# A change to a kernel

A Trainium2 kernel in raw Bass. Each change is traced through the code before it is run; then its result is given, and at the end why.

## The inputs

From the reference program:

~~~python
kernel_name = 'mk_gps_d1_gnn_r16_3d0857'
~~~

The reference program's inputs, by name, type and shape:

~~~text
x: float32 [3125, 256]
src: int32 [100000]
dst: int32 [100000]
edge_attr_3: float32 [100000, 3]
L0_gnn_W1: float32 [256, 259]
L0_gnn_b1: float32 [256]
L0_gnn_W2: float32 [256, 512]
L0_mix_Wq: float32 [4, 256, 256]
L0_mix_Wk: float32 [4, 256, 256]
L0_mix_Wv: float32 [4, 256, 256]
L0_mix_Wo: float32 [4, 256, 256]
L0_mix_bo: float32 [4, 256]
L0_mix_ln1_g: float32 [4, 256]
L0_mix_ln1_b: float32 [4, 256]
L0_mix_W1: float32 [4, 256, 1024]
L0_mix_b1: float32 [4, 1024]
L0_mix_W2: float32 [4, 1024, 256]
L0_mix_b2: float32 [4, 256]
L0_mix_ln2_g: float32 [4, 256]
L0_mix_ln2_b: float32 [4, 256]
L0_ffn_gate_w: float32 [256, 16]
L0_ffn_gate_b: float32 [16]
L0_ffn_w1: float32 [16, 256, 512]
L0_ffn_b1: float32 [16, 512]
L0_ffn_w2: float32 [16, 512, 256]
L0_ffn_b2: float32 [16, 256]
L0_ffn_gamma: float32 [256]
L0_ffn_beta: float32 [256]
~~~

## The kernel

This version passes the check below. Parts that the changes do not touch are left out, as marked.

~~~python
import concourse.bass as bass
from concourse import mybir
from contextlib import ExitStack
INPUTS = ['x', 'src', 'dst', 'edge_attr_3', 'L0_gnn_W1', 'L0_gnn_b1', 'L0_gnn_W2',
          'L0_mix_Wq', 'L0_mix_Wk', 'L0_mix_Wv', 'L0_mix_Wo', 'L0_mix_bo', 'L0_mix_ln1_g', 'L0_mix_ln1_b',
          'L0_mix_W1', 'L0_mix_b1', 'L0_mix_W2', 'L0_mix_b2', 'L0_mix_ln2_g', 'L0_mix_ln2_b',
          'L0_ffn_gate_w', 'L0_ffn_gate_b', 'L0_ffn_w1', 'L0_ffn_b1', 'L0_ffn_w2', 'L0_ffn_b2',
          'L0_ffn_gamma', 'L0_ffn_beta']
def build(nc, x, src, dst, edge_attr, gnn_W1, gnn_b1, gnn_W2,
          Wq, Wk, Wv, Wo, bo, ln1_g, ln1_b, W1, b1, W2, b2, ln2_g, ln2_b,
          gate_w, gate_b, ew1, eb1, ew2, eb2, gamma, beta, out):
    f32, f32r, bf16, i32 = mybir.dt.float32, mybir.dt.float32r, mybir.dt.bfloat16, mybir.dt.int32
    ALU, ACT, AX = mybir.AluOpType, mybir.ActivationFunctionType, mybir.AxisListType
    ds = bass.ds
    N, D = x.shape
    T = 125
    NT = N // T
    GT = 5
    NG = NT // GT
    KD = D // 128
    L = Wq.shape[0]
    H, DH = 8, D // 8
    FF = W1.shape[2]
    NF = FF // 128
    SCALE = DH ** -0.25
# ... lines 26 to 29 left out
    ET = 125
    ST = 4
    SE = ST * ET
    NS = E // SE
    EP = 100
    EC = NS // EP
    NPAIR = NS + NT - 1
# ... lines 37 to 42 left out
    NE, F = ew1.shape[0], ew1.shape[2]
    NFE = F // 128
    SL = 128
    SPLIT = ((0, 112), (112, T))
    MT = (2 * N + NE * (SL - 1)) // SL
# ... lines 48 to 52 left out
    attr_d = dram("attr_d", (NPAIR, ST * 9, ET), bf16)
    brow_d = dram("brow_d", (L, 3, D), bf16)
    erow_d = dram("erow_d", (NE, 3, D), bf16)
    zn_d = dram("zn_d", (N, D), f32)
    nT_d = dram("nT_d", (NG, 128, KD * (GT * T + 1)), f32)
    y_d = [dram(f"y{i}_d", (N + SL, D), f32) for i in range(2)]
    with ExitStack() as ctx:
        def sb(name, shape, dt=f32):
            return ctx.enter_context(nc.sbuf_tensor(name, shape, dt))
# ... lines 62 to 66 left out
        def sem(name):
            return ctx.enter_context(nc.semaphore(name))
        X = sb("X", [T, NT * D])
        agg = sb("agg", [T, NT * D])
        ident = sb("ident", [128, 128])
        identb = sb("identb", [128, 128], bf16)
        ones = sb("ones", [128, 128])
        onesb = sb("onesb", [128, 128], bf16)
# ... lines 75 to 92 stand in the diff
        TTW = GT * T + 1
        TT = sb("TT", [128, KD, TTW])
        TTQ = sb("TTQ", [128, KD, TTW])
        TTQ_flat = TTQ[:, :, :].rearrange("p k n -> p (k n)")
        xT_all = TTQ_flat[:, 0:2 * KD * 128].rearrange("p (i k n) -> p i k n", i=2, n=128)
        QT = sb("QT", [128, KD, GT * T])
# ... lines 99 to 105 stand in the diff
        std5 = sb("std5", [T, GT])
        mvA = sb("mvA", [T, NT, 2])
        stdA = sb("stdA", [T, NT])
        rstd_t = sb("rstd_t", [T, NT])
        shift_t = sb("shift_t", [T, NT])
        st5b = sb("st5b", [T, GT, 6])
        mv5b = sb("mv5b", [T, GT, 2])
# ... lines 113 to 119 stand in the diff
        pm = sb("pm", [128, KD])
        nb = sb("nb", [128, 2, KD])
        cdiff = sb("cdiff", [128, 2, KD])
        corr = sb("corr", [128, 2, 2, KD])
        rk = sb("rk", [128, KD])
# ... lines 125 to 131 stand in the diff
        inv_row = over("inv_row", [T, 2, NT, SL], bf16)
        G = sb("G", [ET, PG * ST, D])
        z = sb("z", [ET, 2, 2 * D])
        zr = sb("zr", [ET, PG, 2, 2 * D], f32r)
        router = over("router", [T, NT * NE * 4 + NE + 2 * GT * NE], f32)
        zl = sb("zl", [ET, 2, 2 * D], f32r)
        onehot = sb("onehot", [ET, PG, ST, T], f32r)
        aT = sb("aT", [128, PG, ET], bf16)
# ... lines 140 to 145 left out
        tile_i = sb("tile_i", [PQ, EC], i32)
# ... lines 147 to 150 left out
        rounds_i = sb("rounds_i", [1, 1], i32)
# ... lines 152 to 155 left out
        SC = hid[:, :, :].rearrange("p f n -> p (f n)")
        dst_tiles = eT[0:EP, :, :].rearrange("p k n -> p (k n)")[:, 0:EC * SE].bitcast(i32)
# ... lines 158 to 197 left out
        gam_s = sb("gam_s", [128, D])
# ... lines 199 to 203 left out
        at_i, row_i = (sb(n, [T, 2 * NT], i32) for n in ("at_i", "row_i"))
        at_b, row_b = (sb(n, [T, 2 * NT], bf16) for n in ("at_b", "row_b"))
        slot_t = sb("slot_t", [SL, MT])
        slot_tok = sb("slot_tok", [SL, MT], i32)
        slot_row = sb("slot_row", [SL, MT], i32)
        slot_w = sb("slot_w", [SL, MT])
# ... lines 210 to 218 left out
        w1t = sb("w1t", [T, NT])
        w2t = sb("w2t", [T, NT])
        e21 = sb("e21", [T, NT])
        NTE, GTE = NT * NE, GT * NE
        sel12 = router[:, 0:2 * NTE]
        mask, counted = router[:, 2 * NTE:3 * NTE], router[:, 3 * NTE:4 * NTE + NE]
# ... lines 225 to 231 stand in the diff
        te = sb("te", [T, NE])
        ce = sb("ce", [T, NE])
        ste = sb("ste", [T, NE])
        onee = sb("onee", [T, NT])
        ejf = sb("ejf", [1, MT])
        ej_row = sb("ej_row", [1, MT], i32)
        ej_hits, ej_sum, ej_col = sb("ej_hits", [XB, NE]), sb("ej_sum", [XB, 1]), sb("ej_col", [XB, 1], i32)
        te_i, te_s = (sb(n, [T, NE], i32) for n in ("te_i", "te_s"))
# ... lines 240 to 253 stand in the diff
        W2_rows = rows_of(W2_s[:, :, :].rearrange("p f d -> p (f d)"))
        XN_B = (es, W2_rows, es, W2_rows, es)
        X_B = (V_rows, W1_rows, qe, G[:, 0:GT, :], hn)
        YB = ((es, qe), (hn, G[:, 0:GT, :]), (V_rows, W1_rows),
              (rows_of(SC), W2_rows), (rows_of(SC, GT * D), rows_of(SC, 2 * GT * D)))
        chosen = agg[:, 0:NT * MT].bitcast(bf16).rearrange("p (k t m) -> p k t m", k=2, m=MT)
        weighed = agg[:, NT * MT:4 * NT * MT].bitcast(bf16).rearrange("p (k t j m) -> p k t j m", k=2, t=NT, m=MT)
        browf, browr = (M_s[0:L + NE, i, :] for i in range(2))
        PROW = (es, qe)
        x_in = [sem(f"x_in{i}") for i in range(NG)]
        gw_in, par_in, dst_in, br_in, late_in = sem("gw_in"), sem("par_in"), sem("dst_in"), sem("br_in"), sem("late_in")
        consts, cdep, wparts_done, ws_done, wT_T, wT_cp = (sem(n) for n in ("consts", "cdep", "wparts_done", "ws_done", "wT_T", "wT_cp"))
        brp_done, brow_out, brow_z = sem("brp_done"), sem("brow_out"), sem("brow_z")
        bo_in, bo_scaled = sem("bo_in"), sem("bo_scaled")
        pid_done, r_mask = sem("pid_done"), sem("r_mask")
        pstat, paggr, p_mv, pstd, prstd = (sem(n) for n in ("pstat", "paggr", "p_mv", "pstd", "prstd"))
        w4_in = sem("w4_in")
        p_out = [sem(f"p_out{i}") for i in range(2)]
        xn_out, zn_out = sem("xn_out"), sem("zn_out")
        zmade = sem("zmade")
        base_step, bc_ready = sem("base_step"), sem("bc_ready")
        t_step, t_idx, rows_in, t_cast, t_T, t_cp, a_split, rounds_done = (sem(n) for n in (
            "t_step", "t_idx", "rows_in", "t_cast", "t_T", "t_cp", "a_split", "rounds_done"))
        a_out = [sem(f"a_out{i}") for i in range(AB)]
        st_ready, e_done, z_done, r_done, lo_done, oh_done, s_done, acc_done = (sem(n) for n in (
            "st_ready", "e_done", "z_done", "r_done", "lo_done", "oh_done", "s_done", "acc_done"))
        g_in = [sem(f"g_in{i}") for i in range(PG * ST)]
        at_in = [sem(f"at_in{i}") for i in range(PG)]
        settle_pool, settle_pe = (sem(f"settle_{n}") for n in ("pool", "pe"))
        ring_full, ring_act, row_full, row_dve = (sem(n) for n in ("ring_full", "ring_act", "row_full", "row_dve"))
        hn_done = sem("hn_done")
        wA_in, wQ_in, wF_in = sem("wA_in"), sem("wQ_in"), sem("wF_in")
        a_stat, a_aggr, a_mv, a_std, a_rstd = (sem(n) for n in ("a_stat", "a_aggr", "a_mv", "a_std", "a_rstd"))
        a_shift = sem("a_shift")
        b_stat, b_aggr, b_std, b_rstd = (sem(n) for n in ("b_stat", "b_aggr", "b_std", "b_rstd"))
        l_init, k_max, nb_done, cd_done, corr_done = (sem(n) for n in (
            "l_init", "k_max", "nb_done", "cd_done", "corr_done"))
        cn_done, rk_done, key_summed = sem("cn_done"), sem("rk_done"), sem("key_summed")
        nT_out, nT_in = [sem(f"nT_out{i}") for i in range(2)], sem("nT_in")
        q_max, q_exp, q_sum, q_rec, q_norm = (sem(n) for n in ("q_max", "q_exp", "q_sum", "q_rec", "q_norm"))
        edges_done, x_added, zn_made = sem("edges_done"), sem("x_added"), sem("zn_made")
        c_ss, c_nrm, c_rn, c_y, c_stat, c_aggr, c_std, c_rstd = (sem(n) for n in (
            "c_ss", "c_nrm", "c_rn", "c_y", "c_stat", "c_aggr", "c_std", "c_rstd"))
        r_step, r_e21, r_exp, r_rank, r_pos, r_split, r_half = (sem(n) for n in (
# ... lines 298 to 308 stand in the diff
        TT_PIECES = (slice(0, PAD), slice(PAD + 1, TTW))
        def tile(buf, t, n=1):
            return buf[:, ds(t * D, n * D)]
        LNU = 2 * KD
        RP = ((0, 2), (2, 3), (3, 5))
        NRP = len(RP)
# ... lines 315 to 323 left out
        RING_C, ROW_C = RING_A + L * RING_L, ROW_A + L * ROW_L
        RING_E, ROW_E = RING_C + 3 * NRP * NG, ROW_C + (NRP + 1) * NG
        ring_x = [RING_C + 2 * NRP * g + NRP * max(g - 2, 0) for g in range(NG)]
        ring_agg = [u + NRP for u in ring_x]
        ring_z = [ring_agg[g + 2] + NRP if g + 2 < NG else RING_E - NRP * (NG - g) for g in range(NG)]
# ... lines 329 to 391 left out
        def dve_low(ge, s):
            for k in range(2):
                nc.vector.wait_ge(r_done, ge * 2 + (k + 1))
                nc.vector.scalar_tensor_tensor(zl[:, k, :], z[:, k, :], 0.0, zr[:, s, k, :].bitcast(f32), ALU.max, ALU.subtract).then_inc(lo_done, 1)
        def dve_acc(ge, reg):
# ... lines 397 to 399 left out
            nc.vector.tensor_tensor(part, sum_bank[0:T, 0:D], part, ALU.add).then_inc(acc_done, 1)
# ... lines 401 to 407 left out
        def dve_edges(e, ge, group, s, first=False, last=False):
# ... lines 409 to 412 left out
            for k in range(2):
# ... lines 414 to 416 left out
                nc.vector.tensor_tensor(z[:, k, :], edge_bank[k][0:ET, :],
                                        G[:, ST * s + 2 * k:ST * s + 2 * k + 2, :].rearrange("p j d -> p (j d)"),
                                        ALU.add).then_inc(z_done, 1)
# ... lines 420 to 424 left out
        def pool_edges(r):
            def group(e, ge, s):
                nc.gpsimd.tensor_copy(stage[s][:, :], src_T[:, ds(e * (PG * ST), PG * ST)]).then_inc(st_ready, 1)
# ... lines 428 to 430 left out
                for j in range(PG * ST):
# ... lines 432 to 435 left out
                    nc.gpsimd.indirect_dma_start(G[:, j, :], None, P_d[:, :],
                                                 bass.IndirectOffsetOnAxis(ap=stage[s][:, j:j + 1], axis=0)).then_inc(g_in[j], 16)
# ... lines 438 to 440 left out
        def sp_attr(ge, e, s, first=False):
            if not first:
                nc.sync.wait_ge(e_done, ge * 2 - 2)
            nc.sync.dma_start(aT[0:3 * ST * 9, s, :], attr_d[ds(e, 1)].to_broadcast([3, ST * 9, ET])).then_inc(at_in[s], 16)
        def dve_tables_a(r):
# ... lines 446 to 450 left out
            if not isinstance(r, int):
                nc.vector.tensor_scalar(pid[:, :], pid[:, :], float(NPAIR), None, ALU.add).then_inc(pid_done, 1)
                nc.vector.wait_ge(pid_done, r)
            for c in range(EC):
                step(nc.vector.tensor_scalar(junk, cum[:, :], pid[:, c:c + 1], None, ALU.is_le, ALU.add, accum_out=tile_f[:, c:c + 1]))
                step(nc.vector.scalar_tensor_tensor(junk, cum[:, :], pid[:, c:c + 1], dg[:, :], ALU.is_le, ALU.mult,
                                                    accum_out=gsum[:, c:c + 1]))
# ... lines 458 to 461 left out
            nc.vector.tensor_tensor(spread_b, ident[0:PQ, 0:PQ].unsqueeze(1).to_broadcast([PQ, EC, PQ]),
                                    blkc[:, :].unsqueeze(2).to_broadcast([PQ, EC, PQ]), ALU.mult).then_inc(t_cast, 1)
        def dve_tables_b(r):
            nc.vector.wait_ge(rows_in, r * (3 * EC * 16) + 3 * EC * 16)
            nc.vector.tensor_copy(src_rows, src_rows.bitcast(i32)).then_inc(t_cast, 1)
            nc.vector.tensor_tensor(dst_rows.rearrange("p (c e) -> p c e", e=SE),
                                    dst_rows.bitcast(i32).rearrange("p (c e) -> p c e", e=SE),
                                    blk125[:, :].unsqueeze(2).to_broadcast([PQ, EC, SE]), ALU.subtract).then_inc(t_cast, 1)
# ... lines 470 to 543 left out
        def _(sp):
# ... lines 545 to 559 left out
            def load(dst_ap, src_ap, s):
                sp.dma_start(dst_ap, src_ap).then_inc(s, 16)
# ... lines 562 to 597 left out
            sp.dma_start(bo8[:, :], bo.rearrange("l d -> (l d)").unsqueeze(0).to_broadcast([128, L * D])).then_inc(bo_in, 16)
# ... lines 599 to 606 left out
            sp.wait_ge(zmade, 2)
# ... lines 608 to 612 left out
            sp.dma_start(erow_d, bparts[L:L + NE, :, :]).then_inc(eb_out, 16)
            sp.wait_ge(brow_out, 16)
            sp.wait_ge(brow_z, 1)
            for l in range(L):
                sp.dma_start(brow[0:3, l * D:(l + 1) * D], brow_d[l]).then_inc(brow_out, 16)
            sp.dma_start(gw_s[:, :, :], gate_w.rearrange("(k p) e -> p k e", p=128)).then_inc(late_in, 16)
            sp.dma_start(gb_s[:, :], gate_b.unsqueeze(0).to_broadcast([T, NE])).then_inc(late_in, 16)
            sp.dma_start(gam_s[:, :], gamma.unsqueeze(0).to_broadcast([128, D])).then_inc(late_in, 16)
# ... lines 621 to 634 left out
            def load_rows(to, rows, g, done):
                for a, b in SPLIT:
                    sp.dma_start(to[a:b, :, :], rows[g * GT * T:(g + 1) * GT * T, :].rearrange("(t p) d -> p t d", p=T)[a:b]).then_inc(done, 16)
            def load_normalised_T(g):
                sp.dma_start(TTQ_flat, nT_d[g]).then_inc(nT_in, 16)
            for l in range(L):
# ... lines 641 to 643 left out
                for g in range(NG):
# ... lines 645 to 650 left out
                    if g == NG - 2:
                        sp.wait_ge(ring_full, ring_k(l, g) + 4)
# ... lines 653 to 683 left out
            sp.wait_ge(ring_full, ring_p(L - 1, NG - 1) + 2 * NF)
            load_rows(X_B[1], x, 1, x_in[1])
            sp.wait_ge(row_full, ROW_C)
            load_rows(XN_B[1], xn_d, 1, rows_back[1])
            more_rounds(sp, rounds, sp_tables, lambda r: attr_group(r * NEG, 0), lambda e, ge: attr_group(ge, e),
                        lambda r: attr_group(r * NEG + (NEG - 1), NEG - 1))
            load_rows(X_B[2], x, 2, x_in[2])
            load_rows(X_B[4], x, 4, x_in[4])
            sp.wait_ge(ring_full, ring_x[0] + NRP)
            load_rows(XN_B[2], xn_d, 2, rows_back[2])
            sp.wait_ge(edges_done, 1)
            load_rows(X_B[3], x, 3, x_in[3])
            for i in range(2):
                sp.dma_start(y_d[i][N:N + SL, :], gam_s[:, :]).then_inc(y_out, 16)
            sp.wait_ge(ring_full, ring_x[1] + NRP)
            load_rows(XN_B[3], xn_d, 3, rows_back[3])
            sp.wait_ge(ring_full, ring_x[2] + NRP)
            load_rows(XN_B[4], xn_d, 4, rows_back[4])
            def keep_rows(g):
                sp.wait_ge(zn_made, g * GT + GT)
                for a, b in SPLIT:
                    sp.dma_start(zn_d[g * GT * T:(g + 1) * GT * T, :].rearrange("(t p) d -> p t d", p=T)[a:b],
                                 agg[a:b, g * GT * D:(g + 1) * GT * D].rearrange("p (t d) -> p t d", d=D)).then_inc(zn_out, 16)
                for a, b in SPLIT:
                    sp.dma_start(y_d[0][g * GT * T:(g + 1) * GT * T, :].rearrange("(t p) d -> p t d", p=T)[a:b],
                                 agg[a:b, g * GT * D:(g + 1) * GT * D].rearrange("p (t d) -> p t d", d=D)).then_inc(y_out, 16)
            for g in range(NG):
                keep_rows(g)
            def expert_tile(m, s, first=False):
# ... lines 713 to 736 stand in the diff
                    for a, b in SPLIT:
                        sp.dma_start(out[(g * GT + j) * T + a:(g * GT + j) * T + b, :], YB[g][0][a:b, j, :]).then_inc(out_done, 16)
            sp.wait_ge(out_done, NT * 32)
        @block.gpsimd
        def _(pool):
            for t, v in ((ident, 0.0), (identb, 0.0), (headmask, 1.0), (tri, 1.0)):
# ... lines 743 to 745 left out
            pool.memset(epsc[:, :], EPS).then_inc(consts, 1)
# ... lines 747 to 768 left out
            pool.iota(thr2[:, :], [[NPAIR, ROUNDS]], base=0, channel_multiplier=0, allow_small_or_imprecise_dtypes=True).then_inc(consts, 1)
            pool.iota(jt[:, :], [[1, MT]], base=0, channel_multiplier=0, allow_small_or_imprecise_dtypes=True).then_inc(consts, 1)
            pool.iota(pid[:, :], [[PQ, EC]], base=0, channel_multiplier=1, allow_small_or_imprecise_dtypes=True).then_inc(consts, 1)
            pool.memset(brow[:, :], 0.0).then_inc(brow_z, 1)
            pool.memset(aT[:, :, :], 1.0).then_inc(zmade, 1)
            pool.memset(agg[:, :], 0.0).then_inc(consts, 1)
            pool.memset(zeros[:, :], 0.0).then_inc(zmade, 1)
# ... lines 776 to 779 left out
            for q in range(4):
                for j in range(3):
                    for h in range(KD):
# ... lines 783 to 785 left out
                        pool.tensor_copy(WS[:, h, q, 3 * ST * 9 + j:3 * ST * 9 + j + 1], wparts[:, j, h, EA:EA + 1]).then_inc(ws_done, 1)
# ... lines 787 to 791 left out
            def gathers(e):
                for j in range(PG * ST):
                    if j % 2 == 0:
                        pool.wait_ge(z_done, e * (2 * PG) + j // 2 + 1)
                    at = e * PG * ST + j
                    pool.indirect_dma_start(G[:, j, :], None, P_d[:, :],
                                            bass.IndirectOffsetOnAxis(ap=src_T[:, at:at + 1], axis=0)).then_inc(g_in[j], 16)
            rounds = round_count(pool)
            for e in range(NEG):
                gathers(e)
                if e == 0:
                    pool.wait_ge(bo_in, 16)
                    pool.tensor_scalar(bo8[:, :], bo8[:, :], 1.0 / H, None, ALU.mult).then_inc(bo_scaled, 1)
# ... lines 805 to 807 left out
                pool_attr(r)
                pool.wait_ge(t_cp, pool.snap(r * 5 + 5))
                pool.sem_inc(settle_pool, 1)
            more_rounds(pool, rounds, pool_tables, pool_edges, None, lambda r: None)
            for g in range(NG):
                part = tile(X, g * GT, GT).rearrange("p (j d) -> p j d", d=D)
# ... lines 814 to 839 stand in the diff
                add_rows(m)
        @block.scalar
        def _(act):
            act.sem_inc(ring_act, 1)
            def std(to, var, s):
                act.activation(to, var, ACT.Sqrt, bias=epsc[0:T, :]).then_inc(s, 1)
            def features(u, loc, gain, shift, to=TT):
                for pc, (a, b) in enumerate(PC):
                    for k in range(KD):
                        i = KD * pc + k
                        act.wait_ge(ring_full, u + i + 1)
                        act.activation(to[:, k, TT_PIECES[pc]], RING[(loc + i) % 3][:, 0:(b - a) * T], ACT.Identity,
                                       bias=shift(k), scale=gain(k)).then_inc(ring_act, 1)
            def copy_tile(u, loc, to, w, parts=128):
                act.wait_ge(ring_full, u + 1)
                act.activation(to, RING[loc % 3][0:parts, 0:256].rearrange("p (k n) -> p k n", k=KD)[:, :, 0:w], ACT.Copy).then_inc(ring_act, 1)
            act.wait_ge(consts, 20)
            def input_std(g):
                act.wait_ge(p_mv, g + 1)
                std(stdA[:, g * GT:(g + 1) * GT], mvA[:, g * GT:(g + 1) * GT, 1], pstd)
            def deviations(a, b, kept):
                act.wait_ge(a_mv, kept)
                std(stdA[:, a * GT:b * GT], mvA[:, a * GT:b * GT, 1], a_std)
# ... lines 863 to 876 left out
            act.activation(W1T[:, :, :].rearrange("p k d -> p (k d)"), bank[6][:, :], ACT.Copy).then_inc(wT_cp, 1)
            for i in range(2):
                act.wait_ge(wT_T, 2 + i)
                act.activation(W2T[:, 2 * i:2 * i + 2, :].rearrange("p k d -> p (k d)"), bank[7 if i == 0 else 5][:, :], ACT.Copy).then_inc(wT_cp, 1)
            for g in range(NG):
                for i, (a, b) in enumerate(RP):
                    u = NRP * g + i
                    act.wait_ge(ring_full, u + 1)
# ... lines 885 to 894 left out
            act.activation(Wst[:, :], bank[3][:, :].bitcast(bf16), ACT.Copy).then_inc(wT_cp, 1)
            act_tables(0)
            with nc.allow_non_contiguous_dma(reason="short vectors to columns"):
                act.dma_start(b1_all[:, :].rearrange("p (h j) -> p h j", j=2), eb1.rearrange("e (h p j) -> p (e h) j", p=128, j=2)).then_inc(b1_in, 16)
# ... lines 899 to 908 left out
            for l in range(L):
# ... lines 910 to 912 left out
                def first_rows(g, js):
                    for j in js:
                        n = g * GT + j
                        act.activation(NORM[g % 2][:, j, :], tile(X, n), ACT.Identity, bias=shift_t[:, n:n + 1],
                                       scale=rstd_t[:, n:n + 1]).then_inc(hn_done, 1)
                def q_softmax(g):
                    act.wait_ge(row_dve, row_q(l, g) + NRP + 1)
                    act.activation(qe[:, :, :], qe[:, :, :], ACT.Exp, scale=SCALE).then_inc(q_exp, 1)
# ... lines 921 to 923 left out
                def queries_T(g):
                    u = ring_qT(l, g)
                    for i, (a, b) in enumerate(RP):
                        act.wait_ge(ring_full, u + i + 1)
                        act.activation(QT[:, :, a * T:b * T], RING[(u + i - RING_A) % 3][:, 0:KD * (b - a) * T].rearrange("p (k n) -> p k n", k=KD),
                                       ACT.Copy).then_inc(ring_act, 1)
                for g in range(NG):
                    u0, q0 = ring_k(l, g), l * (2 * NG) + g * 2
                    for pc, (a, b) in enumerate(PC):
                        act.wait_ge(cd_done, q0 + pc + 1)
                        act.activation(corr[:, g % 2, pc, :], cdiff[:, pc, :], ACT.Exp).then_inc(corr_done, 1)
                        for h in range(KD):
                            act.activation(eT[:, h, a * T:b * T], RING[(u0 + 2 * pc + h - RING_A) % 3][:, 0:(b - a) * T], ACT.Exp,
                                           bias=nb[:, pc, h:h + 1], scale=SCALE,
                                           accum_out=piece_sum[:, g % 2, pc, h:h + 1]).then_inc(ring_act, 1)
# ... lines 939 to 954 left out
                    for i, (a, b) in enumerate(RP):
                        u = ring_k(l, g + 1) - NRP + i
                        act.wait_ge(ring_full, u + 1)
# ... lines 958 to 964 left out
                act.wait_ge(ring_full, uM + 1)
                for k in range(KD):
                    ins = act.activation(ctxF[:, k, :], RING[(uM - RING_A) % 3][:, k * D:k * D + D], ACT.Identity,
                                         bias=ln_col(l, 1, k), scale=ln_col(l, 0, k))
# ... lines 969 to 978 left out
                for g in range(NG):
                    u0, e0 = ring_p(l, g), step_p(l, g)
                    for f in range(NF):
                        for pc, (a, b) in enumerate(PC):
                            u = u0 + 2 * f + pc
                            act.wait_ge(ring_full, u + 1)
                            act.activation(hid[:, f, a * T:b * T], RING[(u - RING_A) % 3][:, 0:(b - a) * T], ACT.Gelu,
                                           bias=b1_s[:, l * NF + f:l * NF + f + 1]).then_inc(ring_act, 1)
# ... lines 987 to 1005 left out
            def pairs_T(u, to):
                for i, (a, b) in enumerate(RP):
                    act.wait_ge(ring_full, u + i + 1)
# ... lines 1009 to 1012 left out
            def lengths(g):
                for i, (a, b) in enumerate(RP):
                    act.wait_ge(row_dve, row_out[g] + i + 2)
                    for j in range(a, b):
                        act.activation(sqj[:, j, :], HLB[g % 2][:, j, :], ACT.Square, accum_out=ss[:, j:j + 1]).then_inc(c_ss, 1)
                act.wait_ge(c_ss, g * GT + GT)
                act.activation(nrm[:, :], ss[:, :], ACT.Sqrt).then_inc(c_nrm, 1)
            pairs_T(ring_agg[0], TT)
            for g in range(NG):
# ... lines 1022 to 1028 left out
                act.wait_ge(c_aggr, g * GT + GT)
                std(std5[:, :], mv5[:, :, 1], c_std)
# ... lines 1031 to 1034 left out
            act.activation(inv_tile[:, :, :, 0:MT].rearrange("p k t m -> p (k t) m"), chosen[:, :, :, :].rearrange("p k t m -> p (k t) m"),
                           ACT.Copy, scale=tok_p[:, :]).then_inc(r_half, 1)
            def slots_T(u, s):
                act.wait_ge(ring_full, u + 1)
                act.activation(xT[s][:, :, :], RING[0][:, 0:KD * SL].rearrange("p (k n) -> p k n", k=KD), ACT.Copy).then_inc(ring_act, 1)
            def hidden(u, s):
                act.wait_ge(ring_full, u + 1)
                for c in range(NFE):
                    ins = act.activation(hT[s % 2][:, c, :], RING[1 + s % 2][:, c * SL:(c + 1) * SL], ACT.Relu, bias=b1e[s][:, c:c + 1])
                ins.then_inc(ring_act, 1)
            def expert_tile(m, s, last=False):
                u = m * 2 + (RING_E + 1)
                if not last:
                    slots_T(u, (s + 1) % 2)
                hidden(u + (0 if last else 1), s)
            slots_T(RING_E, 0)
            hidden(RING_E + 1, 0)
            slots_T(RING_E + 2, 1)
            for i in range(MT // XB - 1):
                for t in range(XB):
# ... lines 1055 to 1063 stand in the diff
            pe.sem_inc(cn_done, 1)
            pe.wait_ge(consts, 20)
            pe.wait_ge(gw_in, 32)
            for k in range(KD):
                for h in range(KD):
                    ins = pe.transpose(bank[6][:, 256 * k + 128 * h:256 * k + 128 * h + 128], gW1[:, h, 128 * k:128 * k + 128], ident[:, :])
            ins.then_inc(wT_T, 1)
# ... lines 1071 to 1104 left out
            def normalised_T(n, u, rows):
                for pc, (a, b) in enumerate(PC):
                    for k in range(KD):
# ... lines 1108 to 1112 left out
                        ins.then_inc(ring_full, 1)
            SETS = 2 * NG
            pe.wait_ge(wT_cp, 3)
            for g in range(NG):
                for i, (a, b) in enumerate(RP):
# ... lines 1118 to 1123 left out
                    ins.then_inc(ring_full, 1)
# ... lines 1125 to 1137 left out
            for l in range(L):
# ... lines 1139 to 1142 left out
                def queries_T(g):
                    pe.wait_ge(q_norm, l * NG + g + 1)
                    for i, (a, b) in enumerate(RP):
# ... lines 1146 to 1150 left out
                        ins.then_inc(ring_full, 1)
# ... lines 1152 to 1169 left out
                for g in range(NG):
                    u0, uT = ring_k(l, g), ring_k(l, g + 1) - NRP
                    pe.wait_ge(ring_act, u0 + 1)
                    for pc, (a, b) in enumerate(PC):
                        for h in range(KD):
# ... lines 1175 to 1182 left out
                            ins.then_inc(ring_full, 1)
# ... lines 1184 to 1191 left out
                    for i, (a, b) in enumerate(RP):
# ... lines 1193 to 1198 left out
                        ins.then_inc(ring_full, 1)
# ... lines 1200 to 1208 left out
                ins.then_inc(ring_full, 1)
# ... lines 1210 to 1218 left out
                for h in range(KD):
                    pe.matmul(row_of(rM + NRP + 1 + h)[:, 0:D], ctxT[:, h, :], Wo_s[:, h, :], start=True, stop=True).then_inc(row_full, 1)
# ... lines 1221 to 1232 left out
                for g in range(NG):
# ... lines 1234 to 1236 left out
                    for f in range(NF):
                        part = slice(128 * f, 128 * f + 128)
                        for pc, (a, b) in enumerate(PC):
# ... lines 1240 to 1245 left out
                            ins.then_inc(ring_full, 1)
# ... lines 1247 to 1267 left out
            def pairs_T(u, rows):
                for i, (a, b) in enumerate(RP):
# ... lines 1270 to 1274 left out
                    ins.then_inc(ring_full, 1)
            def graph_T(g):
                pe.wait_ge(rows_back[g], 32)
# ... lines 1278 to 1290 left out
            pe.wait_ge(acc_done, pe.snap(rounds * NPAIR + 1))
# ... lines 1292 to 1327 left out
            for n, (k, a, b) in enumerate(INV_PARTS):
                pe.wait_ge(inv_cp, 2 + n + 1)
                for t in range(a, b):
                    ins = pe.matmul(RING[2][:, 0:2 * MT], inv_row[:, k, t, :], inv_tile[:, k, t, :], start=k == 0 and t == 0,
                                    stop=k == 1 and t == NT - 1)
                if b == NT:
                    ins.then_inc(inv_done, 1)
            def slots_T(mi, s):
                pe.wait_ge(xs_in[s], mi * 16 + 16)
                for k in range(KD):
# ... lines 1338 to 1351 stand in the diff
                pe.matmul(ROW[s % 2][:, 0:D], onesb[:, :], b2e[s], start=False, stop=True).then_inc(row_full, 1)
            def expert_tile(m, mi, s, first=False, last=False):
# ... lines 1354 to 1360 stand in the diff
                if not first:
                    pe.wait_ge(ring_act, u + 1)
                    down(m - 1, mi - (s == 0), (s - 1) % XB)
            pe.wait_ge(ring_act, RING_E + 1)
            slots_T(0, 0)
            expert_tile(0, 0, 0, first=True)
            def slot_weights(k):
                pe.wait_ge(w_made, 3 * k + 3)
                for t in range(NT):
                    ins = pe.matmul(bank[1][:, 0:3 * MT], inv_row[:, k, t, :], weighed[:, k, t, :, :].rearrange("p j m -> p (j m)"),
# ... lines 1371 to 1373 left out
            pe.wait_ge(ring_act, RING_E + 4)
            expert_tile(1, 0, 1)
            slot_weights(1)
            for m in range(2, XB + 1):
                expert_tile(m, m // XB, m % XB)
            with pe.Fori(1, MT // XB - 1) as i:
                for t in range(XB):
                    s = (1 + t) % XB
                    expert_tile(i * XB + (1 + t), i + (1 + t) // XB, s)
            for m in range(MT - XB + 1, MT):
                expert_tile(m, m // XB, m % XB, last=m == MT - 1)
            pe.wait_ge(ring_act, 2 * MT + RING_E + 1)
            down(MT - 1, (MT - 1) // XB, (MT - 1) % XB)
        @block.vector
        def _(dve):
# ... lines 1389 to 1398 left out
            def aggregate(s_stat, s_aggr, n, st, mv):
                for j in range(GT):
                    dve.wait_ge(s_stat, n + j + 1)
                    dve.bn_aggr(mv[:, j, :], st[:, j, :]).then_inc(s_aggr, 1)
            def stats(rows, s_stat, s_aggr, n, st, mv):
                for j in range(GT):
                    dve.bn_stats(st[:, j, :], rows(j)).then_inc(s_stat, 1)
                aggregate(s_stat, s_aggr, n, st, mv)
            def keep_stats(g, n, s_aggr, s_mv):
                dve.wait_ge(s_aggr, n + GT)
                dve.tensor_copy(mvA[:, ds(g * GT, GT), :], mv5[:, :, :]).then_inc(s_mv, 1)
# ... lines 1410 to 1413 left out
            def input_rows(g):
# ... lines 1415 to 1417 left out
                for n in range(g * GT, (g + 1) * GT):
                    dve.tensor_scalar(tile(X, n), tile(X, n), mvA[:, n:n + 1, 0], rstd_t[:, n:n + 1], ALU.subtract, ALU.mult).then_inc(hn_done, 1)
# ... lines 1420 to 1423 left out
            def edge_tiles():
# ... lines 1425 to 1432 left out
                dve.tensor_tensor(spread, ident[0:EP, 0:EP].unsqueeze(1).to_broadcast([EP, 2 * EC, EP]),
                                  hlb[:, :].unsqueeze(2).to_broadcast([EP, 2 * EC, EP]), ALU.mult).then_inc(bc_ready, 1)
            def attr_weights():
# ... lines 1436 to 1441 left out
                dve.tensor_tensor(w4r[:, :, :], w4[:, :, :], wparts[:, 0, :, :], ALU.subtract).then_inc(wparts_done, 1)
# ... lines 1443 to 1445 left out
                dve.tensor_tensor(wparts[:, 2, :, :], w4r[:, :, :], wparts[:, 1, :, :], ALU.subtract).then_inc(wparts_done, 1)
            def bias_rows():
# ... lines 1448 to 1450 left out
                dve.tensor_tensor(browr[:, :], browf[:, :], bparts[:, 0, :], ALU.subtract).then_inc(brp_done, 1)
# ... lines 1452 to 1454 left out
                dve.tensor_tensor(bparts[:, 2, :], browr[:, :], bparts[:, 1, :], ALU.subtract).then_inc(brp_done, 1)
# ... lines 1456 to 1469 left out
            def normalised(g, rows=hn, js=range(GT)):
                for j in js:
                    dve.tensor_scalar(rows[:, j, :], tile(X, g * GT + j), mvA[:, ds(g * GT + j, 1), 0], rstd_t[:, ds(g * GT + j, 1)],
                                      ALU.subtract, ALU.mult).then_inc(hn_done, 1)
            def inverse_std(a, b, n):
# ... lines 1475 to 1477 left out
                dve.scalar_tensor_tensor(shift_t[:, a * GT:b * GT], mvA[:, a * GT:b * GT, 0], -1.0, rstd_t[:, a * GT:b * GT],
                                         ALU.mult, ALU.mult).then_inc(a_shift, 1)
# ... lines 1480 to 1696 left out
            def rows_sum(g):
# ... lines 1698 to 1704 left out
                for j in range(GT):
                    part = tile(X, g * GT + j)
                    dve.scalar_tensor_tensor(part, rows[:, j, :], rn[:, j:j + 1], part, ALU.mult, ALU.add).then_inc(c_y, 1)
                dve.wait_ge(c_y, g * GT + GT)
                stats(lambda j: tile(X, g * GT + j), c_stat, c_aggr, g * GT, st5, mv5)
            def experts_input(g):
                dve.wait_ge(c_std, g + 1)
                dve.reciprocal(rs5b[:, :], std5[:, :]).then_inc(c_rstd, 1)
                dve.wait_ge(c_rstd, g + 1)
                for j in range(GT):
                    dve.tensor_scalar(tile(agg, g * GT + j), tile(X, g * GT + j), mv5[:, j, 0:1], rs5b[:, j:j + 1],
                                      ALU.subtract, ALU.mult).then_inc(zn_made, 1)
            def logits(g):
                r = row_gate[g]
                dve.wait_ge(row_full, r + 1)
                dve.tensor_tensor(LG[:, g * GTE:(g + 1) * GTE].rearrange("p (t e) -> p t e", e=NE),
                                  ROW[(r - ROW_A) % 2][0:T, 0:GTE].rearrange("p (t e) -> p t e", e=NE),
                                  gb_s[:, :].unsqueeze(1).to_broadcast([T, GT, NE]), ALU.add).then_inc(row_dve, 1)
            def top_two(g):
# ... lines 1724 to 1739 left out
                for t in range(g * GT, (g + 1) * GT):
                    add = dve.tensor_tensor(counted[:, (t + 1) * NE:(t + 2) * NE], counted[:, t * NE:(t + 1) * NE],
# ... lines 1742 to 1744 left out
                add.then_inc(r_mask, 1)
# ... lines 1746 to 1757 left out
            dve.tensor_tensor(e21[:, :], m2[:, :], m1[:, :], ALU.subtract).then_inc(r_e21, 1)
# ... lines 1759 to 1781 left out
            dve.tensor_tensor(chosen[:, :, :, :].rearrange("p k t m -> p (k t) m"), iota_s[:, 0:MT].unsqueeze(1).to_broadcast([T, 2 * NT, MT]),
                              at_b[:, :].unsqueeze(2).to_broadcast([T, 2 * NT, MT]), ALU.is_equal).then_inc(r_split, 1)
            dve.wait_ge(r_split, 3)
            for k in range(2):
                dve.tensor_tensor(inv_tile[:, k, :, MT:2 * MT], chosen[:, k, :, :], tok_t[:, :].unsqueeze(2).to_broadcast([T, NT, MT]),
                                  ALU.mult).then_inc(inv_cp, 1)
# ... lines 1788 to 1792 left out
            dve.scalar_tensor_tensor(slot_tok[:, :], slot_t[:, :], float(T), RING[2][:, 0:MT], ALU.mult, ALU.add).then_inc(inv_done, 1)
            dve.tensor_scalar(slot_t[:, :], slot_t[:, :], 0.0, spare_row[:, :], ALU.is_equal, ALU.mult).then_inc(row_made, 1)
# ... lines 1795 to 1797 left out
            then(dve.tensor_tensor(w2t[:, :], w1t[:, :], e21[:, :], ALU.mult))
            for k, w in enumerate((w1t, w2t)):
                then(dve.tensor_copy(wpart[:, k, 0, :], w[:, :]))
                then(dve.tensor_tensor(wrest[:, k, :], w[:, :], wpart[:, k, 0, :], ALU.subtract))
                then(dve.tensor_copy(wpart[:, k, 1, :], wrest[:, k, :]))
                then(dve.tensor_tensor(wpart[:, k, 2, :], wrest[:, k, :], wpart[:, k, 1, :], ALU.subtract))
                for j in range(3):
                    dve.tensor_tensor(weighed[:, k, :, j, :], chosen[:, k, :, :],
                                      wpart[:, k, j, :].unsqueeze(2).to_broadcast([T, NT, MT]), ALU.mult).then_inc(w_made, 1)
            dve.wait_ge(row_made, 1)
            dve.wait_ge(inv_done, 3)
            dve.tensor_tensor(slot_row[:, :], slot_tok[:, :], slot_t[:, :], ALU.add).then_inc(row_made, 1)
            then(dve.tensor_tensor(ejc, ce[0:1, :].unsqueeze(1).to_broadcast([1, MT, NE]),
                                   jt[0:1, :].unsqueeze(2).to_broadcast([1, MT, NE]), ALU.is_le))
            then(dve.tensor_reduce(ejf[:, :], ejc, AX.X, ALU.add))
            dve.tensor_scalar(ej_row[:, :], ejf[:, :], float(NE - 1), None, ALU.min).then_inc(ej_done, 1)
            dve.wait_ge(w_slots, 2)
            then(dve.tensor_copy(slot_w[:, :], bank[1][:, 0:MT]))
            for j in (1, 2):
                then(dve.tensor_tensor(slot_w[:, :], bank[1][:, j * MT:(j + 1) * MT], slot_w[:, :], ALU.add))
            for m in range(MT):
                dve.wait_ge(row_full, m + (ROW_E + 1))
                if m >= 2:
                    dve.wait_ge(sum_out[m % 2], m // 2 * 16)
                dve.tensor_scalar(yo[m % 2][:, :], ROW[m % 2][:, 0:D], slot_w[:, m:m + 1], None, ALU.mult).then_inc(row_dve, 1)
# ... lines 1823 to 1841 stand in the diff
            measure(0)
            for g in range(NG):
                if g + 1 < NG:
                    measure(g + 1)
                finish(g)
def kernel(**inputs):
# ... lines 1848 to 1860 left out
~~~

## The check

Each version is built for the chip and then run in the instruction-level simulator with its race detector on. The run must end, and the outputs must be finite and agree with the reference within bounds. A version can fail by a data race, a semaphore race, a deadlock, NaN or inf, wrong values, a read of memory that it has not written, or a refusal by the build. The simulator fills memory that was never written with NaN and refuses most reads of bytes that still belong to an earlier tile.

## Change 1, to the kernel above

~~~diff
--- before.py
+++ after.py
@@ -75,18 +75,23 @@
         iota_n = sb("iota_n", [128, T])
         headmask = sb("headmask", [128, 128])
         epsc = sb("epsc", [128, 1])
-        Wq_s, Wk_s, Wv_s, Wo_s = (sb(f"W{n}_s", [128, KD, D]) for n in "qkvo")
+        W_att = sb("W_att", [128, 4 * KD * D])
+        Wq_s, Wk_s, Wv_s, Wo_s = (W_att[:, i * KD * D:(i + 1) * KD * D].rearrange("p (k d) -> p k d", d=D) for i in range(4))
         W1_s = sb("W1_s", [128, KD, FF])
         W2_s = sb("W2_s", [128, NF, D])
         lnp = sb("lnp", [128, L * 8])
         b1_s = sb("b1_s", [128, L * NF])
+        XB, XS = 8, 4
         brow = sb("brow", [128, L * D], bf16)
-        bo8 = sb("bo8", [128, L * D])
-        W1T = sb("W1T", [128, KD, D])
-        W2T = sb("W2T", [128, 2 * KD, D])
-        Wst = sb("Wst", [128, 4 * D], bf16)
-        hn = sb("hn", [T, GT, D])
-        es = sb("es", [T, GT, D])
+        W_out = sb("W_out", [128, (L + 2 * KD) * D])
+        bo8 = W_out[:, 0:L * D]
+        M_s, ctxS = (W_out[:, (L + i * KD) * D:(L + (i + 1) * KD) * D].rearrange("p (k d) -> p k d", d=D) for i in range(2))
+        W_gnn = sb("W_gnn", [128, (3 * KD + 2) * D])
+        W1T = W_gnn[:, 0:KD * D].rearrange("p (k d) -> p k d", d=D)
+        W2T = W_gnn[:, KD * D:3 * KD * D].rearrange("p (k d) -> p k d", d=D)
+        Wst = W_gnn[:, 3 * KD * D:(3 * KD + 2) * D].bitcast(bf16)
+        hn_es = sb("hn_es", [128, 2 * GT * D])
+        hn, es = (hn_es[0:T, i * GT * D:(i + 1) * GT * D].rearrange("p (j d) -> p j d", d=D) for i in range(2))
         qe = sb("qe", [T, GT, D])
         inv_tile = over("inv_tile", [T, 2, NT, 2 * MT], bf16)
         PAD = PC[0][1] * T
@@ -99,7 +104,6 @@
         hn2 = sb("hn2", [T, GT, D])
         eT = sb("eT", [128, KD, GT * T])
         hid = sb("hid", [128, NF, GT * T])
-        M_s = sb("M_s", [128, KD, D])
         b1_all = sb("b1_all", [128, NE * NFE])
         st5 = sb("st5", [T, GT, 6])
         mv5 = sb("mv5", [T, GT, 2])
@@ -113,7 +117,6 @@
         std5b = sb("std5b", [T, GT])
         rs5b = sb("rs5b", [T, GT])
         rs5 = sb("rs5", [T, GT])
-        ctxS = sb("ctxS", [128, KD, D])
         key_sum = sb("key_sum", [128, KD])
         piece_sum = sb("piece_sum", [128, 2, 2, KD])
         ctxT = sb("ctxT", [128, KD, 128])
@@ -125,7 +128,8 @@
         qm = sb("qm", [T, GT, H])
         qs = sb("qs", [T, GT, H])
         qr = sb("qr", [T, GT, H])
-        src_T = sb("src_T", [ET, NPAIR * ST], i32)
+        src_TB = sb("src_TB", [128, NPAIR * ST], i32)
+        src_T, b2x = src_TB[0:ET, :], src_TB[:, 0:(XB - L) * D // 2].bitcast(bf16)
         dst_T = sb("dst_T", [ET, NPAIR * ST])
         blk_row = sb("blk_row", [1, NPAIR], i32)
         stage = [sb(f"stage{i}", [ET, PG * ST], i32) for i in range(2)]
@@ -225,7 +229,6 @@
         lg2, rtmp = (router[:, 4 * NTE + NE + GTE * i:4 * NTE + NE + GTE * (i + 1)] for i in range(2))
         eT_flat = eT[:, :, :].rearrange("p k n -> p (k n)")
         chosen_at, slotp = eT_flat[0:T, 0:2 * NTE], eT_flat[0:T, 2 * NTE:3 * NTE]
-        XB = 4
         INV_PARTS = ((0, 0, NT), (1, 0, 15), (1, 15, NT))
         jt = sb("jt", [T, MT])
         ejc = eT_flat[0:1, 0:MT * NE].rearrange("p (m e) -> p m e", e=NE)
@@ -240,14 +243,17 @@
         posf = sb("posf", [T, 2 * NT])
         pos = sb("pos", [T, 2 * NT], i32)
         W1e = [W1_s[:, :, F * i:F * i + F] for i in range(2)] + [
-            SC[:, KD * F * i:KD * F * (i + 1)].rearrange("p (k f) -> p k f", f=F) for i in range(2)]
+            SC[:, KD * F * i:KD * F * (i + 1)].rearrange("p (k f) -> p k f", f=F) for i in range(2)] + [
+            buf[:, 0:KD * F].rearrange("p (k f) -> p k f", f=F) for buf in (W_att, W_out, W_gnn, hn_es)]
         W2e = [W2_s[:, NFE * i:NFE * i + NFE, :] for i in range(2)] + [
-            SC[:, 2 * KD * F + NFE * D * i:2 * KD * F + NFE * D * (i + 1)].rearrange("p (c d) -> p c d", d=D) for i in range(2)]
+            SC[:, 2 * KD * F + NFE * D * i:2 * KD * F + NFE * D * (i + 1)].rearrange("p (c d) -> p c d", d=D) for i in range(2)] + [
+            buf[:, KD * F:KD * F + NFE * D].rearrange("p (c d) -> p c d", d=D) for buf in (W_att, W_out, W_gnn, hn_es)]
         b1e = [sb(f"b1e{i}", [128, NFE]) for i in range(XB)]
-        b2e = [brow[:, D * i:D * i + D] for i in range(XB)]
+        b2e = [brow[:, D * i:D * i + D] for i in range(L)] + [b2x[:, D * i:D * i + D] for i in range(XB - L)]
         xs = [TTQ_flat[:, (KD + i) * D:(KD + i) * D + D] for i in range(2)] + [TT[:, i, 0:D] for i in range(2)]
         xT = [xT_all[:, i, :, :] for i in range(2)]
         hT = [QT[:, i, 0:NFE * SL].rearrange("p (c n) -> p c n", n=SL) for i in range(2)]
+        tot, neg, sqs = (sb(n, [T, 2, GT]) for n in ("tot", "neg", "sqs"))
         yo = [sb("yo0", [128, D])[:, :], eT[:, 1, D:2 * D]]
         rows_of = lambda flat, at=0: flat[0:T, at:at + GT * D].rearrange("p (j d) -> p j d", d=D)
         W1_rows = rows_of(W1_s[:, :, :].rearrange("p k f -> p (k f)"))
@@ -298,11 +304,13 @@
             "r_step", "r_e21", "r_exp", "r_rank", "r_pos", "r_split", "r_half"))
         xb_done, ej_done, inv_done, inv_cp = sem("xb_done"), sem("ej_done"), sem("inv_done"), sem("inv_cp")
         b1_in, eb_out = sem("b1_in"), sem("eb_out")
-        xs_in, w1_in, w2_in = ([sem(f"{n}_in{i}") for i in range(XB)] for n in ("xs", "w1", "w2"))
+        xs_in = [sem(f"xs_in{i}") for i in range(XS)]
+        w_in = [sem(f"w_in{i}") for i in range(XB)]
         y_out, row_made, w_made, w_slots, y_sum = (sem(n) for n in ("y_out", "row_made", "w_made", "w_slots", "y_sum"))
         sum_out = [sem(f"sum_out{i}") for i in range(2)]
         rows_back = [sem(f"rows_back{g}") for g in range(NG)]
         f_n, out_done = sem("f_n"), sem("out_done")
+        y_mean = sem("y_mean")
         def tt_cols(j):
             at = j * T + (j >= PC[0][1])
             return slice(at, at + T)
@@ -713,24 +721,31 @@
                 ex = sp.value_load(ej_col[m:m + 1, 0:1] if first else ej_row[0:1, ds(m, 1)], min_val=0, max_val=NE - 1)
                 if not first:
                     sp.wait_ge(row_dve, m + (ROW_E + 2 - XB))
-                load(W1e[s], ew1[ds(ex, 1)].rearrange("o (k p) f -> p (o k) f", p=128), w1_in[s])
-                load(b1e[s][:, :], b1_all[:, ds(ex * NFE, NFE)], w1_in[s])
-                load(W2e[s].rearrange("p (h j) d -> p h (j d)", j=2), ew2[ds(ex, 1)].rearrange("o (h p j) d -> p (o h) (j d)", p=128, j=2), w2_in[s])
-                load(b2e[s][0:3, :], erow_d[ds(ex, 1)].rearrange("o r d -> (o r) d"), w2_in[s])
+                load(W1e[s], ew1[ds(ex, 1)].rearrange("o (k p) f -> p (o k) f", p=128), w_in[s])
+                load(b1e[s][:, :], b1_all[:, ds(ex * NFE, NFE)], w_in[s])
+                load(W2e[s].rearrange("p (h j) d -> p h (j d)", j=2), ew2[ds(ex, 1)].rearrange("o (h p j) d -> p (o h) (j d)", p=128, j=2), w_in[s])
+                load(b2e[s][0:3, :], erow_d[ds(ex, 1)].rearrange("o r d -> (o r) d"), w_in[s])
             sp.wait_ge(b1_in, 16)
             sp.wait_ge(eb_out, 16)
             sp.wait_ge(ej_done, 1)
             for s in range(XB):
+                if s == L:
+                    sp.wait_ge(zmade, 3)
+                if s == 6:
+                    sp.wait_ge(xs_in[0], 16)
                 expert_tile(s, s, first=True)
             sp.wait_ge(ej_done, 2)
             with sp.Fori(1, MT // XB) as i:
                 for s in range(XB):
                     expert_tile(i * XB + s, s)
+            def load_sum(g, i):
+                load_rows(YB[g][i], y_d[i], g, rows_back[g])
             for i in range(2):
                 sp.wait_ge(sum_out[i], MT // 2 * 16)
-            for g in range(NG):
+                load_sum(0, i)
+            for g in range(1, NG):
                 for i in range(2):
-                    load_rows(YB[g][i], y_d[i], g, rows_back[g])
+                    load_sum(g, i)
             for g in range(NG):
                 for j in range(GT):
                     sp.wait_ge(f_n, g * (2 * GT) + GT + j + 1)
@@ -814,26 +829,27 @@
                 pool.wait_ge(x_in[g], 64)
                 pool.wait_ge(row_dve, row_f2(L - 1, g) + NRP + 1)
                 pool.tensor_tensor(part, part, X_B[g][:, :, :], ALU.add).then_inc(x_added, 1)
+            pool.memset(b2x, 0.0).then_inc(zmade, 1)
             pool.wait_ge(inv_done, 3)
             pool.wait_ge(late_in, 64)
             def slot_rows(m):
-                if m >= XB:
-                    pool.wait_ge(ring_full, RING_E + 1 + max(2 * (m - XB) - (m > XB + 1), 0))
-                pool.indirect_dma_start(xs[m % XB], None, zn_d[:, :],
-                                        bass.IndirectOffsetOnAxis(ap=slot_tok[:, m:m + 1], axis=0)).then_inc(xs_in[m % XB], 16)
+                if m >= XS:
+                    pool.wait_ge(ring_full, RING_E + 1 + max(2 * (m - XS) - (m > XS + 1), 0))
+                pool.indirect_dma_start(xs[m % XS], None, zn_d[:, :],
+                                        bass.IndirectOffsetOnAxis(ap=slot_tok[:, m:m + 1], axis=0)).then_inc(xs_in[m % XS], 16)
             def add_rows(m):
                 pool.wait_ge(row_dve, m + (ROW_E + 2))
                 if m >= 2:
                     pool.wait_ge(sum_out[m % 2], m // 2 * 16)
                 pool.indirect_dma_start(y_d[m % 2][:, :], bass.IndirectOffsetOnAxis(ap=slot_row[:, m:m + 1], axis=0), yo[m % 2][:, :], None,
                                         compute_op=ALU.add).then_inc(sum_out[m % 2], 16)
-            for m in range(XB):
+            for m in range(XS):
                 slot_rows(m)
             pool.wait_ge(row_made, 2)
             pool.wait_ge(y_out, 2 * NG * 32 + 32)
             for m in range(MT):
-                if m + XB < MT:
-                    slot_rows(m + XB)
+                if m + XS < MT:
+                    slot_rows(m + XS)
                 if m % 8 == 4 and m // 8 < NG:
                     part = tile(X, m // 8 * GT, GT).rearrange("p (t d) -> p t d", d=D)
                     pool.tensor_tensor(part, part, bet_s[0:T, :].unsqueeze(1).to_broadcast([T, GT, D]), ALU.add).then_inc(xb_done, 1)
@@ -1055,9 +1071,15 @@
                     expert_tile(i * XB + (1 + t), (1 + t) % XB)
             for m in range(MT - XB + 1, MT):
                 expert_tile(m, m % XB, last=m == MT - 1)
+            def squares(g):
+                act.wait_ge(y_mean, g + 1)
+                for j in range(GT):
+                    act.activation(YB[g][1][:, j, :], YB[g][0][:, j, :], ACT.Square, bias=neg[:, g % 2, j:j + 1],
+                                   accum_out=sqs[:, g % 2, j:j + 1]).then_inc(c_ss, 1)
+                act.wait_ge(c_ss, NT + (g + 1) * GT)
+                act.activation((std5b if g % 2 else std5)[:, :], sqs[:, g % 2, :], ACT.Sqrt, bias=epsc[0:T, :], scale=1.0 / D).then_inc(c_std, 1)
             for g in range(NG):
-                act.wait_ge(c_aggr, g * GT + (NT + GT))
-                std(*((std5b[:, :], mv5b[:, :, 1]) if g % 2 else (std5[:, :], mv5[:, :, 1])), c_std)
+                squares(g)
         @block.tensor
         def _(pe):
             pe.sem_inc(s_done, 2)
@@ -1338,14 +1360,13 @@
                     ins = pe.transpose(RING[0][:, SL * k:SL * (k + 1)], xs[s][:, 128 * k:128 * k + 128], ident[:, :])
                 ins.then_inc(ring_full, 1)
             def up(mi, s):
-                pe.wait_ge(w1_in[s], mi * 32 + 32)
+                pe.wait_ge(w_in[s], mi * 64 + 64)
                 for c in range(NFE):
                     for k in range(KD):
                         ins = pe.matmul(RING[1 + s % 2][:, c * SL:(c + 1) * SL], W1e[s][:, k, c // 2 * 256 + c % 2:c // 2 * 256 + 256:2], xT[s % 2][:, k, :],
                                         start=k == 0, stop=k == KD - 1)
                 ins.then_inc(ring_full, 1)
             def down(m, mi, s):
-                pe.wait_ge(w2_in[s], mi * 32 + 32)
                 pe.wait_ge(row_dve, m + ROW_E)
                 for c in range(NFE):
                     pe.matmul(ROW[s % 2][:, 0:D], hT[s % 2][:, c, :], W2e[s][:, c, :], start=c == 0, stop=False)
@@ -1354,7 +1375,7 @@
                 u = m * 2 + (RING_E + 1)
                 pe.wait_ge(ring_act, u + 1 if first else u)
                 if not last and not first:
-                    slots_T(mi + (s + 1) // XB, (s + 1) % XB)
+                    slots_T(mi * (XB // XS) + (s + 1) // XS, (s + 1) % XS)
                 up(mi, s)
                 if first:
                     slots_T(0, 1)
@@ -1823,19 +1844,19 @@
             dve.wait_ge(xb_done, NG)
             def measure(g):
                 dve.wait_ge(rows_back[g], 96)
-                st, mv = (st5b, mv5b) if g % 2 else (st5, mv5)
                 for j in range(GT):
-                    dve.tensor_tensor(YB[g][0][:, j, :], YB[g][0][:, j, :], YB[g][1][:, j, :], ALU.add).then_inc(y_sum, 1)
+                    dve.scalar_tensor_tensor(YB[g][0][:, j, :], YB[g][0][:, j, :], 1.0, YB[g][1][:, j, :], ALU.mult, ALU.add,
+                                             accum_out=tot[:, g % 2, j:j + 1]).then_inc(y_sum, 1)
                 dve.wait_ge(y_sum, g * GT + GT)
-                stats(lambda j: YB[g][0][:, j, :], c_stat, c_aggr, g * GT + NT, st, mv)
+                dve.tensor_scalar(neg[:, g % 2, :], tot[:, g % 2, :], -1.0 / D, None, ALU.mult).then_inc(y_mean, 1)
+                dve.wait_ge(y_mean, g + 1)
             def finish(g):
-                y, mv, dev, rs = YB[g][0], *((mv5b, std5b, rs5b) if g % 2 else (mv5, std5, rs5))
+                y, dev, rs = YB[g][0], *((std5b, rs5b) if g % 2 else (std5, rs5))
                 dve.wait_ge(c_std, g + (NG + 1))
                 dve.reciprocal(rs[:, :], dev[:, :]).then_inc(c_rstd, 1)
-                dve.wait_ge(c_aggr, g * GT + (NT + GT))
                 for j in range(GT):
-                    dve.scalar_tensor_tensor(y[:, j, :], y[:, j, :], mv[:, j, 0:1], gam_s[0:T, :], ALU.subtract, ALU.mult).then_inc(f_n, 1)
-                dve.wait_ge(c_rstd, g + (NG + 1))
+                    dve.scalar_tensor_tensor(y[:, j, :], y[:, j, :], neg[:, g % 2, j:j + 1], gam_s[0:T, :], ALU.add, ALU.mult).then_inc(f_n, 1)
+                dve.wait_ge(c_rstd, NG + g + 1)
                 for j in range(GT):
                     dve.wait_ge(f_n, g * (2 * GT) + j + 1)
                     dve.scalar_tensor_tensor(y[:, j, :], y[:, j, :], rs[:, j:j + 1], tile(X, g * GT + j), ALU.mult, ALU.add).then_inc(f_n, 1)
~~~

### Trace

1. Hunks in diff order.
   - Wq/Wk/Wv/Wo become views of `W_att`; bo8, M_s, ctxS of `W_out`; W1T, W2T, Wst of `W_gnn`; hn and es of `hn_es`. XB goes from 4 to 8, and XS=4 is new.
   - M_s and ctxS lose their old allocations. src_T becomes a view of `src_TB`, which also holds `b2x`.
   - W1e, W2e, b1e and b2e grow to 8 slots; tot, neg and sqs are new.
   - Semaphores: xs_in[4], w_in[8] and y_mean replace xs, w1 and w2.
   - SP: all four weight loads increment w_in; waits at s==L and s==6; the first result loads are split between the two sum_out waits.
   - Pool: b2x memset, and XS in the gathers.
   - ACT: `squares`. PE: w_in waits and xs index. DVE: `measure` and `finish` rewritten.

2. Constants. The five-entry tables give NG=5, NT=25, N=3125. The KD*D copy into one bank gives D=256, KD=2. Two W1e slices and the QT and bank widths fit F=512, NFE=4. The old b2e views of brow need L at least 4; taken as 4. NE=8 gives MT=(6250+1016)//128=56, and NE=16 gives 64. Both are divisible by 8, so the last tile has s=7 either way.

3. Do the new weight slots fit? Each needs KD*F + NFE*D = 1024+1024 = 2048 columns. W_att is 4*2*256=2048, W_out is (4+4)*256=2048, W_gnn is 8*256=2048, and hn_es is 2560. All fit. The merged buffers match the removed ones in bytes per partition, so growth is only tens of bytes plus four b1e tensors.

4. Does b2x fit in src_TB? It takes (8-4)*256//2=512 int32 columns. The t_cp count of 5 per round fits EC=2, so NS=200, NPAIR=224 and 896 columns. It fits. Who zeroes rows 3..127? `pool.memset(b2x, 0.0).then_inc(zmade, 1)`, the third zmade increment after aT and zeros, and SP waits for 3 before slot 4. Could that memset hit src_T while a gather still reads it? Pool first waits `x_in[3]` at 64, and SP issues those loads after `edges_done`. Ordered.

5. Are the old contents of W_att, W_out, W_gnn and hn_es dead at the first weight loads? SP waits `ej_done` 1, which DVE reaches after the routing that follows the logits of every group. PE completes matmuls in order, so the logits' row_full covers the attention and GNN matmuls. hn was read by Pool for x_added, ahead of the b2x memset whose zmade 3 is awaited at s==L. The exact ej_done line is left out, but nothing printed contradicts the order.

6. Can the waits at s==L or s==6 hang? zmade 3 needs x_added. xs_in[0]=16 needs inv_done 3 and late_in 64. None of these needs an expert weight. No cycle.

7. Counts in the tile loop. SP tile m waits row_dve at m+ROW_E+2-8, which means tile m-8 has left DVE; slot m%8 is then free. w_in gets 4*16=64 per trip, and `up` waits mi*64+64, which covers W2 and b2 for `down` as well.
   - xs: for m=0 the next is slots_T(0,1).
   - For m=11 (mi=1, s=3) the index is 2+1=3 and slot 0, wait 64; tile 12 is the fourth use of slot 0. Correct.
   - For m=54 the index is 12+1=13 and slot 3, wait 224; tile 55 is use 14. Correct.

8. Final statistics. `measure` sums into tot, and neg is -tot/D. ACT squares y+neg into YB[g][1] after y_mean, then takes sqrt(sum/D+eps). c_ss started at NT=25 from `lengths`, and the wait NT+(g+1)*GT agrees. The neg and sqs parity slots return at g+2, after finish(g), which waits c_std NG+g+1. `finish` adds neg, which equals subtracting the mean. Ordered and correct.

9. The split result loads. The code now reads:
   `for i in range(2): sp.wait_ge(sum_out[i], MT // 2 * 16)` followed inside the loop by `load_sum(0, i)`.
   For i=0 the wait is sum_out[0] >= 28*16, meaning the scatter of even tile 54 is complete. Then `load_rows(YB[0][0], y_d[0], 0, ...)` writes es. Question: is es free at that time?

10. es is hn_es[0:125, 1280:2560]. W2e[7] is hn_es[:, 1024:2048]. They share columns 1280 to 2047 on partitions 0 to 124. Tile 55 has s=7, so `down(55, 6, 7)` on PE reads W2e[7] as the moving operand.

11. Does sum_out[0]=448 imply that down(55) is complete? add_rows(54) waits row_dve at 54+ROW_E+2, which is DVE's scale of tile 54, itself after down(54)'s row_full. down(55) comes later on PE. It waits for ring_act of hidden(55) and for row_dve at 55+ROW_E, and row_full 55 feeds only DVE tile 55, then add_rows(55), then sum_out[1]. Pool issues add_rows(55) after add_rows(54), so nothing before the first load carries news of tile 55.

12. Could an earlier SP wait order it? SP's last tile wait, for m=55, is row_dve at 55+ROW_E-6, which reaches tile 47 only. Then comes sum_out[0]. SP never waits row_full or row_dve for tile 55 before load_sum(0,0). The old code waited for both sum_out semaphores before any result load, and es was no weight buffer then. y_d[0] itself is complete at this point, so the hazard is only on SBUF bytes. The second load, into qe, follows sum_out[1] and is safe.

13. Weighing. Steps 3 to 8 close. The DMA write of es against PE's read of W2e[7] in down(55) is a write after read with no semaphore path between them. In time, the scatter of tile 54 (about 2 µs by the Trainium skill's DMA page) may let down(55) finish first, so values may come out right; the missing order stands on every schedule. The forecast is a data race on hn_es at the end of the expert phase.

Verdict before the run: it fails with a data race (chance of passing: 14 in 100).

### Result

The version failed with a data race.

~~~text
RaceCondition: Single-core race (core 0)
WRITE(hn_es) without proper synchronization with prior op READ(hn_es) which is PE instruction #6886, but this WRITE is only synchronized with PE instructions through #6884. The current op is SDMA packets on HWDGE queue of SP (qSPDynamicHW) engines 0,1,2,3,4,5,6,7,8,9,10,11,12,13,14,15 (#691 on engine 0).
Prior Instruction I-19267 :  PE Matmult out=[dt.float32@bank0_set:[[512, 128], [1, 256]]] in=[dt.float32@hn_es_set+1280:[[2560, 128], [1, 256]], dt.float32@QT_set+753:[[1250, 128], [1, 128]]] start_tensor_calc=False stop_tensor_calc=False tile_size=(128, 128) tile_position=(0, 0) 
Current Instruction I-1472 :  SP DMACopy wait:S[sum_out0]>=512 out=[dt.float32@hn_es_set+1280:[[2560, 112], [256, 5], [1, 256]]] in=[dt.float32@y0_d_set:[[256, 112], [32000, 5], [1, 256]]] queue=qSPDynamicHW mode=Copy oob_is_err=True cce_op=AluOpType.bypass single_packet=False ant_dge_precooked=True  update:S[rows_back0]+=16
~~~

## Trying a fix

Steps 9 to 12 found it. S[sum_out0]>=512 makes MT=64, so the unfinished tile is 63, not 55. PE #6886 reads hn_es+1280, likely chunk 1 of W2e[7]. The load before `sum_out[1]` must go to qe, which holds no expert weights.

~~~diff
--- before.py
+++ after.py
@@ -261,5 +261,5 @@
         XN_B = (es, W2_rows, es, W2_rows, es)
         X_B = (V_rows, W1_rows, qe, G[:, 0:GT, :], hn)
-        YB = ((es, qe), (hn, G[:, 0:GT, :]), (V_rows, W1_rows),
+        YB = ((qe, es), (hn, G[:, 0:GT, :]), (V_rows, W1_rows),
               (rows_of(SC), W2_rows), (rows_of(SC, GT * D), rows_of(SC, 2 * GT * D)))
         chosen = agg[:, 0:NT * MT].bitcast(bf16).rearrange("p (k t m) -> p k t m", k=2, m=MT)
~~~

The early load now writes qe, and es is written only after sum_out[1] reaches 512, which follows down(63) through DVE and Pool. The later groups already follow both waits. The sum commutes, and `rows_back` still reaches 96. `squares` now overwrites es, and the output leaves from qe. The remaining risks are an unprinted use of YB or qe, and a fault in the new statistics that the race hid. Chance of passing: 87 in 100.

The patched version passed the check.

The patched version passed. It was not run on a chip. The patch cures the fault: `es` is now loaded after `sum_out[1]`, which covers the last odd tile. The early load stays, so nothing of the change is given up. In the cause, "must go to qe" is too strong: a wait for the last tile's `row_dve` before that load would also have ordered it. The freedom of qe also rests on left-out lines.

## Why change 1 failed

A semaphore raised per parity proves only the work that its own increments follow. The scatter of the last even tile, 62, says nothing of `down(63)`, which follows the `down` of tile 62 on PE, and slot 7 belongs to odd tiles. The Trainium skill's overview page calls unsynchronised access to one memory a real hazard: a chip could overwrite the last tile's weights while PE reads them, though the scatter's latency may hide it (not run).

The trace in hindsight. The forecast was right. Steps 9 to 12 decided it: early load, overlap on `es`, missing order. Step 2 left MT at 56 or 64; the message's 512 settles 64. False at MT=64: step 9, "sum_out[0] >= 28*16", is 32*16=512, last even tile 62; step 11, "sum_out[0]=448", is 512, and its "nothing before the first load carries news of tile 55" holds only from `down(63)` on, since `sum_out[0]` at 512 proves tile 62 and so tile 55; step 12, "for m=55", is m=63, whose wait is ROW_E+57 and reaches tile 55, so SP does wait for tile 55 before `load_sum(0, 0)`; step 13, the scatter of tile 54 and "down(55)", are tile 62 and `down(63)`. Step 10 names a real read of `W2e[7]`, but the read that races is the later `down(63, 7, 7)`. Step 3, "only tens of bytes", is 120 bytes for tot, neg and sqs, besides 64 for b1e. Step 5 rested on the left-out `ej_done` path; steps 2 and 4 inferred L and EC. The pass of the patched version supports the rewritten statistics of step 8, which the first run had not shown to give right values.

To carry over. When a load is moved ahead of one of several waits, or its buffer gains another use, check that the waits left before it together cover the last access to every byte that it overwrites.
